# A change to a kernel

A Trainium2 kernel in raw Bass. Each change is traced through the code before it is run; then its result is given, and at the end why.

## The inputs

From the reference program:

~~~python
kernel_name = 'mk_decoder_postln_d1_seqx_r8_5469e0'
~~~

The reference program's inputs, by name, type and shape:

~~~text
x: float32 [16, 64, 512]
ctx_4096: float32 [16, 64, 512]
L0_attn_Wq: float32 [512, 512]
L0_attn_Wk: float32 [512, 128]
L0_attn_Wv: float32 [512, 128]
L0_attn_Wo: float32 [512, 512]
L0_xattn_Wq: float32 [512, 64]
L0_xattn_Wkv: float32 [1024, 64]
L0_xattn_Wout: float32 [64, 512]
L0_xattn_b_out: float32 [64]
L0_xattn_g: float32 [1, 64, 1]
L0_ffn_gate_w: float32 [16, 512]
L0_ffn_bias: float32 [16]
L0_ffn_Wg: float32 [16, 256, 512]
L0_ffn_Wu: float32 [16, 256, 512]
L0_ffn_Wd: float32 [16, 512, 256]
L0_ffn_Sg: float32 [256, 512]
L0_ffn_Su: float32 [256, 512]
L0_ffn_Sd: float32 [512, 256]
~~~

## The kernel

This version passes the check below. Parts that the changes do not touch are left out, as marked.

~~~python
from contextlib import ExitStack
import concourse.bass as bass
import concourse.mybir as mybir
import numpy as np
F32, F16, BF16, U32 = mybir.dt.float32, mybir.dt.float16, mybir.dt.bfloat16, mybir.dt.uint32
ALU = mybir.AluOpType
ACT = mybir.ActivationFunctionType
AX = mybir.AxisListType
B, S, H = 16, 64, 512
PAIRS = B // 2
HC = H // 128
NHQ, NHKV, D = 32, 8, 16
# ... lines 13 to 15 left out
E, TOPK, I = 16, 4, 256
EPS = 1e-5
WS = 64.0
# ... lines 19 to 26 stand in the diff
    return not isinstance(count, int) or count > 0
def decoder_layer(nc, d):
    ctx = ExitStack()
    with ctx:
        def sb(name, shape, dt=F32):
            return ctx.enter_context(nc.sbuf_tensor(name, shape, dt))
# ... lines 33 to 35 left out
        def sem(name):
            return ctx.enter_context(nc.semaphore(name))
        ident = sb("ident", [128, 128])
        eps = sb("eps", [128, 1])
        gbias = sb("gbias", [128, E])
        xres = sb("xres", [128, PAIRS, H])
        xf_h = sb("xf_h", [128, PAIRS, HC, 128], F16)
        xf_l = sb("xf_l", [128, PAIRS, HC, 128], F16)
        score = sb("score", [128, PAIRS, E])
        sh_raw_t = sb("sh_raw", [128, WEXP])
        before = sb("before", [128, E, E])
# ... lines 47 to 115 left out
        st2 = sb_pairs("st2", [128, 6])
        mv2 = sb_pairs("mv2", [128, 2])
        ln2 = sb_pairs("ln2", [128, 1])
# ... lines 119 to 124 stand in the diff
        pk = ctx.enter_context(nc.psum_tensor("pk", [128, 1024], F32))
        px = ctx.enter_context(nc.psum_tensor("px", [128, 1024], F32))
        pgu = pk[:].rearrange("p (i c) -> p i c", i=2)
        py = px[:].rearrange("p (i c) -> p i c", i=2)
        pzt = pf[:, 0:256]
        s_const, s_wraw = sem("s_const"), sem("s_wraw")
        s_setv, s_setp, s_seta = sem("s_setv"), sem("s_setp"), sem("s_seta")
        s_ld_xt, s_ld_x, s_ld_c, s_ld_ct = (sem(n) for n in ("s_ld_xt", "s_ld_x", "s_ld_c", "s_ld_ct"))
        s_xh, s_xl, s_qkv, s_rope, s_vbd = (sem(n) for n in ("s_xh", "s_xl", "s_qkv", "s_rope", "s_vbd"))
        s_qkt, s_qts, s_kbd, s_sc = (sem(n) for n in ("s_qkt", "s_qts", "s_kbd", "s_sc"))
        s_amax, s_asub, s_aexp, s_asum, s_arec = (sem(n) for n in ("s_amax", "s_asub", "s_aexp", "s_asum", "s_arec"))
        s_anorm, s_pt, s_pts, s_pv, s_ot, s_wo = (sem(n) for n in ("s_anorm", "s_pt", "s_pts", "s_pv", "s_ot", "s_wo"))
        s_ln1, s_rs1 = sem("s_ln1"), sem("s_rs1")
        s_ch, s_cl, s_x1h, s_x1l = (sem(n) for n in ("s_ch", "s_cl", "s_x1h", "s_x1l"))
        s_kmm, s_kmax, s_kneg, s_kexp, s_ktr, s_kts = (sem(n) for n in ("s_kmm", "s_kmax", "s_kneg", "s_kexp", "s_ktr", "s_kts"))
        s_kx, s_kxs, s_m, s_krec, s_mts = (sem(n) for n in ("s_kx", "s_kxs", "s_m", "s_krec", "s_mts"))
        s_qmm, s_qmax, s_qsub, s_qexp, s_qsum, s_qrec = (sem(n) for n in ("s_qmm", "s_qmax", "s_qsub", "s_qexp", "s_qsum", "s_qrec"))
        s_qnorm, s_qtr, s_xq = (sem(n) for n in ("s_qnorm", "s_qtr", "s_xq"))
        s_fin, s_oc, s_osq, s_var, s_vln, s_rst = (sem(n) for n in ("s_fin", "s_oc", "s_osq", "s_var", "s_vln", "s_rst"))
# ... lines 144 to 151 stand in the diff
        SETA, SETV = 5, 16
        def walk(eng, attention, iteration):
            attention(0)
            iteration(0, True, True, False)
            iteration(1, True, True, True)
            with eng.Fori(2, PAIRS - 1) as j:
                iteration(j, True, True, True)
            iteration(PAIRS - 1, False, True, True)
# ... lines 160 to 173 left out
        with nc.Block() as block:
            @block.sync
            def _(sp):
# ... lines 177 to 184 left out
                def load_c(j):
                    if due(2 * j):
                        sp.wait_ge(s_cl, 2 * j)
                    sp.dma_start(ctx_st[:], d["ctx"][bass.ds(j, 1)].rearrange("o p h -> (o p) h")).then_inc(s_ld_c, 16)
                def load_ct(j):
                    if due(j):
                        sp.wait_ge(s_kx, j)
                    sp.dma_start(ctxt_st[:], d["ctxt"][bass.ds(j, 1)].rearrange("o p c t -> (o p) c t")).then_inc(s_ld_ct, 16)
                def iteration(j, last):
                    if last < 2:
                        load_xt(j + 2)
                    load_ct(j)
# ... lines 197 to 202 stand in the diff
                for name, tile in CONSTS:
                    sp.dma_start(tile[:], d[name]).then_inc(s_const, 16)
                for name, tile in RAW[1:]:
                    sp.dma_start(tile[:], d[name]).then_inc(s_wraw, 16)
                load_c(0)
# ... lines 208 to 219 stand in the diff
                def qkv(j):
                    pe.wait_ge(s_xh, j + 1)
# ... lines 222 to 367 left out
                def iteration(j, attend, keys, prev):
# ... lines 369 to 423 left out
            def _(act):
# ... lines 425 to 520 left out
                def root_o(j):
                    act.wait_ge(s_var, j + 1)
                    act.activation(ort[:], pf[:], ACT.Ln, bias=eps[:]).then_inc(s_vln, 1)
                    act.wait_ge(s_vln, j + 1)
                    act.activation(ort[:], ort[:], ACT.Exp, scale=-0.5).then_inc(s_rst, 1)
                def root2(j):
# ... lines 527 to 529 left out
                    act.activation(rstd2[:], ln2[:], ACT.Exp, scale=-0.5).then_inc(s_rs2, 1)
                def x2t_hi(j):
                    act.wait_ge(s_x2t, j + 1)
# ... lines 533 to 539 stand in the diff
                    values(j)
                    q_out(j)
# ... lines 542 to 551 left out
                def iteration(j, attend, keys, prev):
# ... lines 553 to 611 left out
            def _(dve):
# ... lines 613 to 727 left out
                def iteration(j, attend, keys, prev):
                    for u in range(8):
                        qj, qu = q_tile(j, u, 0)
                        tj, tu = q_tile(j, u, 1)
                        if u == 0 and prev:
                            k_sums(j - 1)
                        if u == 0 and prev and keys:
                            norm1_stats(j)
                        if u == 1 and prev and keys:
                            norm1(j)
                        if prev:
                            if u == 6:
                                norm2(j - 1)
                            if u == 7:
                                x2t_lo(j - 1)
                        if q_runs(j, u, 1, keys, prev):
                            q_total(tj, tu)
                        if keys:
                            k_max(j, u)
                        if q_runs(j, u, 0, keys, prev):
                            q_max(qj, qu)
                        if prev and u == 2:
                            m_out(j - 1)
                        if attend:
                            if u == 1:
                                rotate(j + 1)
                            if u == 2:
                                key_blocks(j + 1)
                            if u == 3:
                                a_softmax(j + 1, 0)
                            if u == 4:
                                a_total(j + 1, 0)
                                a_softmax(j + 1, 1)
                            if u == 5:
                                a_total(j + 1, 1)
                        if prev and u == 5:
                            norm2_stats(j - 1)
# ... lines 765 to 790 left out
            def _(pool):
# ... lines 792 to 836 left out
                def iteration(j, attend, keys, prev):
                    for u in range(8):
                        tj, tu = q_tile(j, u, 1)
                        if attend and u == 0:
                            split_x(j + 1)
                        if keys and prev:
                            if u == 1:
                                pool.wait_ge(s_cl, 2 * j + 2)
                            if u in (2, 3):
                                if due(2 * j + u - 1):
                                    pool.wait_ge(s_x1l, 2 * j + u - 1)
                        if attend and u == 7:
                            pool.wait_ge(s_cl, 2 * j + 3)
                        if q_runs(j, u, 1, keys, prev):
                            q_norm(tj, tu)
                        if keys and prev:
                            if u < 3:
                                if due(8 * j + u - 2):
                                    pool.wait_ge(s_qnorm, 8 * j + u - 2)
                            if u == 0:
                                split_c(j, 1)
                            if u in (1, 2):
                                split_x1(j, u - 1)
                        if attend:
                            if u in (4, 5):
                                a_norm(j + 1, u - 4)
                            if u == 6:
                                if due(8 * j + u - 2):
                                    pool.wait_ge(s_qnorm, 8 * j + u - 2)
                                split_c(j + 1, 0)
                        if prev and u == 7:
                            keep_x2(j - 1)
                walk(pool, attention, iteration)
        pairs_stack.close()
        w_h = sb("w_h", [128, 2, WEXP], F16)
        w_l = sb("w_l", [128, 2, WEXP], F16)
        sg = sb("sg", [128, 2, I])
        z = sb("z", [128, 2, I])
# ... lines 875 to 889 stand in the diff
        sh_h = sb("sh_h", [128, WEXP], F16)
        sh_l = sb("sh_l", [128, WEXP], F16)
        tri = sb("tri", [128, 128], F16)
        count = sb("count", [128, 128])
        token = sb("token", [128, PAIRS])
# ... lines 895 to 900 stand in the diff
        end = sb("end", [128, E])
        by_pair = sb("by_pair", [128, E])
        pairs_f = sb("pairs_f", [128, 1])
        pairs_i = sb("pairs_i", [128, 1], mybir.dt.int32)
        wk = sb("wk", [128, PAIRS, TOPK])
        posk = sb("posk", [128, PAIRS, TOPK])
        basek = sb("basek", [128, PAIRS, TOPK])
        tile_in = sb("tile_in", [128, PAIRS, TOPK])
        lane = sb("lane", [128, PAIRS, TOPK])
        slot_i = sb("slot_i", [128, PAIRS * TOPK], U32)
# ... lines 911 to 916 stand in the diff
        at_w = sb("at_w", [128, 4], U32)
        at_x = sb("at_x", [128, 4], U32)
        xg = sb("xg", [128, 4, H])
        xg_h = sb("xg_h", [128, 2, HC, 128], F16)
# ... lines 921 to 935 stand in the diff
        def pairs_of_blocks(eng):
            return eng.value_load(pairs_i[0:1, 0:1], min_val=0, max_val=BLOCKS // 4) + BLOCKS // 4
# ... lines 938 to 945 stand in the diff
                n = pairs_of_blocks(sp)
                with sp.Fori(0, n) as p:
                    for q in range(4):
                        sp.wait_ge(s_yo, 4 * p + q + 1)
# ... lines 950 to 999 stand in the diff
                def turn_x(t, bank):
                    for c in range(HC):
                        mm = pe.transpose(pa[:, 512 * bank + 128 * c:512 * bank + 128 * c + 128],
                                          xg[:, t, 128 * c:128 * c + 128], ident[:])
                    mm.then_inc(s_xt, 1)
                def turn_z(q):
                    for c in range(2):
                        mm = pe.transpose(pzt[:, 128 * c:128 * c + 128], z[:, (q + 1) % 2, 128 * c:128 * c + 128], ident[:])
                    mm.then_inc(s_zt, 1)
                def project(q):
                    own = (q - 2) % 4 // 2
# ... lines 1011 to 1015 left out
                def pair(p, first, last):
                    for q in range(4):
# ... lines 1018 to 1040 left out
                        if not (first and q < 2):
# ... lines 1042 to 1044 left out
                            if not (first and q < 4):
                                pe.wait_ge(s_yo, 4 * p + q - 3)
                            project(q)
# ... lines 1048 to 1054 stand in the diff
                with pe.Fori(1, n - 1) as p:
                    pair(p, False, False)
                pair(n - 1, False, True)
# ... lines 1058 to 1060 left out
                pe.wait_ge(s_dnl, 2 * n)
                pe.wait_ge(s_yo, 4 * n - 3)
                project(0)
# ... lines 1064 to 1085 stand in the diff
                def split_dn(s):
                    act.activation(w_h[:, s, GUC:WEXP], dn_raw[:, s], ACT.Copy, scale=WS).then_inc(s_dnh, 1)
                def split_x(q):
                    act.activation(xg_h[:, q % 2].rearrange("p c t -> p (c t)"), pa[:, XT[q % 2]], ACT.Copy).then_inc(s_gxh, 1)
                def turned(q):
                    act.activation(z_h[:, (q + 1) % 2].rearrange("p c t -> p (c t)"), pzt[:], ACT.Copy).then_inc(s_zh, 1)
                def out(q):
                    act.activation(ysb[:, (q + 1) % 2], py[:, (q + 1) % 2, :], ACT.Copy, scale=1 / (WS * ZS)).then_inc(s_yo, 1)
                def pair(p, first, last):
                    for q in range(4):
# ... lines 1096 to 1127 left out
                        if not (first and q < 2):
                            act.wait_ge(s_z, 4 * p + q - 1)
                        act.activation(sg[:, q % 2, :], pgu[:, q % 2, 0:I], ACT.Silu, scale=1 / WS).then_inc(s_sg, 1)
                        if not (first and q < 1):
                            act.wait_ge(s_zt, 4 * p + q)
                            if not (first and q < 3):
                                act.wait_ge(s_y, 4 * p + q - 2)
# ... lines 1135 to 1142 stand in the diff
                split_gu(0, 0)
                split_gu(0, 1)
                pair(0, True, False)
                with act.Fori(1, n - 1) as p:
# ... lines 1147 to 1154 left out
                act.wait_ge(s_sty[0], 32 * n - 16)
                out(1)
# ... lines 1157 to 1162 stand in the diff
                    act.wait_ge(s_rs3, 2 * i + 1)
                    act.activation(rstd3[:, i, :], ln3[:, i, :], ACT.Exp, scale=-0.5).then_inc(s_rs3, 1)
            @block.vector
            def _(dve):
                steps = 0
                def step(ins):
                    nonlocal steps
# ... lines 1170 to 1267 stand in the diff
                def split_gu(s, piece):
                    lo, hi = PIECES[piece]
                    dve.scalar_tensor_tensor(w_l[:, s, lo:hi], gu_raw[:, s, lo:hi], WS, w_h[:, s, lo:hi],
                                             ALU.mult, ALU.subtract).then_inc(s_gul, 1)
                def split_x(q):
                    dve.tensor_tensor(xg_l[:, q % 2].rearrange("p c t -> p (c t)"), pa[:, XT[q % 2]],
                                      xg_h[:, q % 2].rearrange("p c t -> p (c t)"), ALU.subtract).then_inc(s_gxl, 1)
                def turned(q):
                    dve.tensor_tensor(z_l[:, (q + 1) % 2].rearrange("p c t -> p (c t)"), pzt[:],
                                      z_h[:, (q + 1) % 2].rearrange("p c t -> p (c t)"), ALU.subtract).then_inc(s_zl, 1)
# ... lines 1278 to 1305 left out
                with dve.Fori(1, n - 1) as p:
                    pair(p, False, False)
# ... lines 1308 to 1400 stand in the diff
                    pool.indirect_dma_start(yg[:, m % 8], None, y_rows,
                                            bass.IndirectOffsetOnAxis(ap=slot_i[:, m:m + 1], axis=0)).then_inc(s_yg[m % 8], 16)
# ... lines 1403 to 1454 left out
~~~

## The check

Each version is built for the chip and then run in the instruction-level simulator with its race detector on. The run must end, and the outputs must be finite and agree with the reference within bounds. A version can fail by a data race, a semaphore race, a deadlock, NaN or inf, wrong values, a read of memory that it has not written, or a refusal by the build. The simulator fills memory that was never written with NaN and refuses most reads of bytes that still belong to an earlier tile.

## Change 1, to the kernel above

~~~diff
--- before.py
+++ after.py
@@ -19,8 +19,7 @@
 NEG = -1e30
 BLOCKS = B * S * TOPK // 256 + E
 TILES = 2 * BLOCKS
-SEL_STEP, PAIRS_STEP, ONEHOT_STEP, ROWS_STEP, TABLES_STEP = 10, 27, 44, 48, 49
-POS_SLOT = 3
+SEL_STEP, PAIRS_STEP, ROWS_STEP, TABLES_STEP = 9, 24, 28, 43
 WEXP = 2 * I * HC + H * I // 128
 ZS = 16.0
 def due(count):
@@ -119,6 +118,7 @@
         rstd2 = sb_pairs("rstd2", [128, 1])
         x2_st = sb_pairs("x2_st", [128, H])
         sh_raw = sh_raw_t[:]
+        x2_rows = nc.dram_tensor("x2_rows", (B * S, H), F32, kind="Internal").ap()
         y_rows = nc.dram_tensor("y_rows", (TILES * 128, H), F32, kind="Internal").ap()
         pa = ctx.enter_context(nc.psum_tensor("pa", [128, 1536], F32))
         pf = ctx.enter_context(nc.psum_tensor("pf", [128, 512], F32))
@@ -144,8 +144,8 @@
         s_ln2, s_rs2, s_x2st, s_x2t, s_xfh, s_xfl, s_gate, s_score = (
             sem(n) for n in ("s_ln2", "s_rs2", "s_x2st", "s_x2t", "s_xfh", "s_xfl", "s_gate", "s_score"))
         s_y2 = sem("s_y2")
-        s_zero = sem("s_zero")
-        s_out = [sem(f"s_out{i}") for i in range(2)]
+        s_zero, s_ldsh, s_x2w = sem("s_zero"), sem("s_ldsh"), sem("s_x2w")
+        s_out = [sem(f"s_out{i}") for i in range(4)]
         s_route, s_gu, s_sg, s_z, s_zt, s_zh, s_zl, s_y, s_acc = (
             sem(n) for n in ("s_route", "s_gu", "s_sg", "s_z", "s_zt", "s_zh", "s_zl", "s_y", "s_acc"))
         s_stat3, s_rs3, s_norm3 = sem("s_stat3"), sem("s_rs3"), sem("s_norm3")
@@ -197,6 +197,11 @@
                     if last < 3:
                         load_x(j + 1)
                         load_c(j + 1)
+                def store_x2(j):
+                    sp.wait_ge(s_x2st, j + 1)
+                    if due(16 * j):
+                        sp.wait_ge(s_x2w, 16 * j)
+                    sp.dma_start(x2_rows[bass.ds(128 * j, 128)], xres[:, bass.ds(j, 1), :].rearrange("p o h -> p (o h)")).then_inc(s_x2w, 16)
                 for name, tile in RAW[:1]:
                     sp.dma_start(tile[:], d[name]).then_inc(s_wraw, 16)
                 load_xt(0)
@@ -208,12 +213,19 @@
                 load_x(0)
                 load_xt(1)
                 iteration(0, 1)
-                with sp.Fori(1, PAIRS - 2) as j:
+                iteration(1, 1)
+                with sp.Fori(2, PAIRS - 2) as j:
                     iteration(j, 1)
-                iteration(PAIRS - 2, 2)
-                iteration(PAIRS - 1, 3)
+                    store_x2(j - 2)
                 sp.dma_start(y_rows[128 * TILES // 2:].rearrange("(t p) h -> p t h", p=128),
                              zero[:].unsqueeze(1).to_broadcast([128, TILES // 2, H])).then_inc(s_zero, 16)
+                iteration(PAIRS - 2, 2)
+                store_x2(PAIRS - 4)
+                iteration(PAIRS - 1, 3)
+                store_x2(PAIRS - 3)
+                sp.dma_start(sh_raw, d["wsh"]).then_inc(s_ldsh, 16)
+                store_x2(PAIRS - 2)
+                store_x2(PAIRS - 1)
                 sp.wait_ge(s_zero, 16)
             @block.tensor
             def _(pe):
@@ -533,7 +545,7 @@
                     act.activation(xf_h[:, bass.ds(j, 1)].rearrange("p o c t -> p (o c t)"), pf[:], ACT.Copy).then_inc(s_xfh, 1)
                 def score_out(j):
                     act.wait_ge(s_gate, j + 1)
-                    act.activation(score[:, bass.ds(j, 1), :].rearrange("p o e -> p (o e)"), pf[:, 0:E], ACT.Exp,
+                    act.activation(score[:, bass.ds(j, 1), :].rearrange("p o e -> p (o e)"), pf[:, 0:E], ACT.Copy,
                                    scale=-1 / WS).then_inc(s_score, 1)
                 def attention(j):
                     split_x(j)
@@ -875,15 +887,12 @@
         z_h = sb("z_h", [128, 2, 2, 128], F16)
         z_l = sb("z_l", [128, 2, 2, 128], F16)
         sig = sb("sig", [128, PAIRS, E])
-        rank = sb("rank", [128, PAIRS, E])
         total = sb("total", [128, PAIRS])
         st3 = sb("st3", [128, PAIRS, 6])
         mv3 = sb("mv3", [128, PAIRS, 2])
         ln3 = sb("ln3", [128, PAIRS, 1])
         rstd3 = sb("rstd3", [128, PAIRS, 1])
-        y3 = sb("y3", [128, 2, H])
-        cmp_gt = sb("cmp_gt", [128, PAIRS, E, E])
-        cmp_eq = sb("cmp_eq", [128, PAIRS, E, E])
+        y3 = sb("y3", [128, 4, H])
         SLOT, GUC = WEXP // 6, 4 * I * HC // 2
         gu_raw = sb("gu_raw", [128, 2, GUC])
         dn_raw = sb("dn_raw", [128, 2, WEXP - GUC])
@@ -895,6 +904,10 @@
         ones = sb("ones", [128, 128], F16)
         sel = sb("sel", [128, PAIRS, E], F16)
         mask = sb("mask", [128, PAIRS, TOPK, E])
+        top = sb("top", [128, PAIRS, 8])
+        top_e = sb("top_e", [128, PAIRS, 8], U32)
+        top_f = sb("top_f", [128, PAIRS, 8])
+        count_h = sb("count_h", [128, 128], F16)
         pick = sb("pick", [128, PAIRS, TOPK, E])
         blocks = sb("blocks", [128, E])
         begin = sb("begin", [128, E])
@@ -911,6 +924,7 @@
         at_lane = sb("at_lane", [128, PAIRS * TOPK, 128], F16)
         at_tile = sb("at_tile", [128, PAIRS * TOPK, TILES], F16)
         owner = sb("owner", [128, BLOCKS, E])
+        earlier = sb("earlier", [128, E, E])
         row_f = sb("row_f", [128, BLOCKS])
         row_i = sb("row_i", [128, BLOCKS], U32)
         ids = sb("ids", [128, TILES], U32)
@@ -921,15 +935,17 @@
         xg_l = sb("xg_l", [128, 2, HC, 128], F16)
         ysb = sb("ysb", [128, 2, H])
         yg = sb("yg", [128, 8, H])
-        x2_rows = nc.dram_tensor("x2_rows", (B * S, H), F32, kind="Internal").ap()
-        s_ldsh, s_tab, s_x2w, s_shh, s_shl, s_pos, s_ids = (
-            sem(n) for n in ("s_ldsh", "s_tab", "s_x2w", "s_shh", "s_shl", "s_pos", "s_ids"))
+        s_tab, s_sco, s_shh, s_shl, s_pos, s_ids = (
+            sem(n) for n in ("s_tab", "s_sco", "s_shh", "s_shl", "s_pos", "s_ids"))
         h_gu, h_sg, h_z, h_zt, h_zh, h_zl, h_y = (sem(n) for n in ("h_gu", "h_sg", "h_z", "h_zt", "h_zh", "h_zl", "h_y"))
         s_xt, s_gxh, s_gxl, s_guh, s_gul, s_dnh, s_dnl, s_stage, s_yo, s_add = (
             sem(n) for n in ("s_xt", "s_gxh", "s_gxl", "s_guh", "s_gul", "s_dnh", "s_dnl", "s_stage", "s_yo", "s_add"))
         s_ldgu, s_lddn, s_sty = ([sem(f"{n}{i}") for i in range(2)] for n in ("s_ldgu", "s_lddn", "s_sty"))
+        s_max, s_put = sem("s_max"), sem("s_put")
+        s_passed = sem("s_passed")
         s_ldx = [sem(f"s_ldx{i}") for i in range(4)]
         s_yg = [sem(f"s_yg{i}") for i in range(8)]
+        EARLY, LATE = range(0, PAIRS // 2), range(PAIRS // 2, PAIRS)
         SHARED = [(1024 * c, 1024 * (c + 1)) for c in range(3)]
         PIECES = [(0, 512), (512, GUC)]
         XT = [slice(0, 512), slice(512, 1024)]
@@ -938,8 +954,6 @@
         with nc.Block() as block:
             @block.sync
             def _(sp):
-                sp.dma_start(sh_raw, d["wsh"]).then_inc(s_ldsh, 16)
-                sp.dma_start(x2_rows.rearrange("(i p) h -> p i h", p=128), xres[:]).then_inc(s_x2w, 16)
                 for name, tile in (("tri", tri), ("count", count), ("token", token)):
                     sp.dma_start(tile[:], d[name]).then_inc(s_tab, 16)
                 sp.wait_ge(s_route, PAIRS_STEP)
@@ -950,50 +964,51 @@
                         sp.dma_start(y_rows[bass.ds(512 * p + 128 * q, 128)], ysb[:, q % 2]).then_inc(s_sty[q % 2], 16)
                 for i in range(PAIRS):
                     sp.wait_ge(s_norm3, i + 1)
-                    sp.dma_start(d["out"][i], y3[:, i % 2]).then_inc(s_out[i % 2], 16)
+                    sp.dma_start(d["out"][i], y3[:, i % 4]).then_inc(s_out[i % 4], 16)
                 for sent in s_out:
-                    sp.wait_ge(sent, 16 * (PAIRS // 2))
+                    sp.wait_ge(sent, 16 * (PAIRS // 4))
             @block.tensor
             def _(pe):
-                for i in range(PAIRS + 2):
-                    if i < PAIRS:
-                        if i == 0:
-                            pe.wait_ge(s_shl, 3)
-                        if i >= 2:
-                            pe.wait_ge(h_z, i - 1)
-                        for n, (x, w) in enumerate(((xf_h, sh_h), (xf_h, sh_l), (xf_l, sh_h))):
-                            for c in range(HC):
-                                mm = pe.matmul(pgu[:, i % 2, :], x[:, i, c, :], w[:, 512 * c:512 * c + 512],
-                                               start=(n == 0 and c == 0), stop=(n == 2 and c == HC - 1))
-                        mm.then_inc(h_gu, 1)
-                    if 1 <= i <= PAIRS:
-                        pe.wait_ge(h_z, i)
-                        if i >= 2:
+                def shared(tiles):
+                    first, behind = tiles[0], tiles[-1] + 1
+                    for i in range(first, behind + 2):
+                        if i < behind:
+                            if i >= 2:
+                                pe.wait_ge(h_z, i - 1)
+                            for n, (x, w) in enumerate(((xf_h, sh_h), (xf_h, sh_l), (xf_l, sh_h))):
+                                for c in range(HC):
+                                    mm = pe.matmul(pgu[:, i % 2, :], x[:, i, c, :], w[:, 512 * c:512 * c + 512],
+                                                   start=(n == 0 and c == 0), stop=(n == 2 and c == HC - 1))
+                            mm.then_inc(h_gu, 1)
+                        if first < i <= behind:
+                            pe.wait_ge(h_z, i)
+                            if i >= 2:
+                                pe.wait_ge(h_zl, i - 1)
+                            for c in range(2):
+                                mm = pe.transpose(pzt[:, 128 * c:128 * c + 128], z[:, (i - 1) % 2, 128 * c:128 * c + 128], ident[:])
+                            mm.then_inc(h_zt, 1)
+                        if i >= first + 2:
                             pe.wait_ge(h_zl, i - 1)
-                        for c in range(2):
-                            mm = pe.transpose(pzt[:, 128 * c:128 * c + 128], z[:, (i - 1) % 2, 128 * c:128 * c + 128], ident[:])
-                        mm.then_inc(h_zt, 1)
-                    if i >= 2:
-                        pe.wait_ge(h_zl, i - 1)
-                        if i >= 4:
-                            pe.wait_ge(s_acc, i - 3)
-                        for n, (x, w) in enumerate(((z_h, sh_h), (z_h, sh_l), (z_l, sh_h))):
-                            for c in range(2):
-                                mm = pe.matmul(py[:, i % 2, :], x[:, i % 2, c, :], w[:, 2048 + 512 * c:2560 + 512 * c],
-                                               start=(n == 0 and c == 0), stop=(n == 2 and c == 1))
-                        mm.then_inc(h_y, 1)
-                    if i == POS_SLOT:
-                        pe.wait_ge(s_tab, 48)
-                        pe.wait_ge(s_route, SEL_STEP)
-                        pe.matmul(pa[:, 0:128], tri[:], sel[:].rearrange("p i e -> p (i e)"), start=True, stop=False)
-                        for k in range(1, PAIRS):
-                            pe.matmul(pa[:, 16 * k:128], ones[:], sel[:, 0:PAIRS - k, :].rearrange("p i e -> p (i e)"),
-                                      start=False, stop=(k == PAIRS - 1))
-                        for k in range(PAIRS):
-                            mm = pe.matmul(pa[:, 512:512 + E], ones[:], sel[:, k, :], start=(k == 0), stop=(k == PAIRS - 1))
-                        mm.then_inc(s_pos, 1)
-                pe.wait_ge(s_route, ONEHOT_STEP)
+                            if i >= 4:
+                                pe.wait_ge(s_acc, i - 3)
+                            for n, (x, w) in enumerate(((z_h, sh_h), (z_h, sh_l), (z_l, sh_h))):
+                                for c in range(2):
+                                    mm = pe.matmul(py[:, i % 2, :], x[:, i % 2, c, :], w[:, 2048 + 512 * c:2560 + 512 * c],
+                                                   start=(n == 0 and c == 0), stop=(n == 2 and c == 1))
+                            mm.then_inc(h_y, 1)
+                pe.wait_ge(s_tab, 48)
+                pe.wait_ge(s_route, SEL_STEP)
+                pe.matmul(pa[:, 0:128], tri[:], sel[:].rearrange("p i e -> p (i e)"), start=True, stop=False)
+                for k in range(1, PAIRS):
+                    pe.matmul(pa[:, 16 * k:128], ones[:], sel[:, 0:PAIRS - k, :].rearrange("p i e -> p (i e)"),
+                              start=False, stop=(k == PAIRS - 1))
+                for k in range(PAIRS):
+                    mm = pe.matmul(pa[:, 512:512 + E], ones[:], sel[:, k, :], start=(k == 0), stop=(k == PAIRS - 1))
+                mm.then_inc(s_pos, 1)
+                pe.wait_ge(s_shl, 3)
+                shared(EARLY)
                 for k in range(PAIRS * TOPK):
+                    pe.wait_ge(s_put, 2 * k + 2)
                     mm = pe.matmul(pa[:, 1024:1024 + TILES], at_lane[:, k, :], at_tile[:, k, :],
                                    start=(k == 0), stop=(k == PAIRS * TOPK - 1))
                 mm.then_inc(s_ids, 1)
@@ -1048,7 +1063,7 @@
                 pe.wait_ge(s_route, PAIRS_STEP)
                 n = pairs_of_blocks(pe)
                 pe.wait_ge(s_route, TABLES_STEP)
-                pe.wait_ge(s_acc, PAIRS)
+                pe.wait_ge(s_acc, len(EARLY))
                 pe.wait_ge(s_ldx[0], 16)
                 turn_x(0, 0)
                 pair(0, True, False)
@@ -1064,22 +1079,29 @@
                 pe.wait_ge(s_zl, 4 * n)
                 pe.wait_ge(s_yo, 4 * n - 2)
                 project(1)
+                pe.wait_ge(s_yo, 4 * n)
+                shared(LATE)
             @block.scalar
             def _(act):
+                act.wait_ge(s_route, 2)
+                act.activation(score[:], score[:], ACT.Exp).then_inc(s_sco, 1)
                 act.wait_ge(s_ldsh, 16)
                 for lo, hi in SHARED:
                     act.activation(sh_h[:, lo:hi], sh_raw[:, lo:hi], ACT.Copy, scale=WS).then_inc(s_shh, 1)
-                for i in range(PAIRS + 1):
-                    if i < PAIRS:
-                        act.wait_ge(h_gu, i + 1)
-                        if i >= 2:
-                            act.wait_ge(h_z, i - 1)
-                        act.activation(sg[:, i % 2, :], pgu[:, i % 2, 0:I], ACT.Silu, scale=1 / WS).then_inc(h_sg, 1)
-                    if i >= 1:
-                        act.wait_ge(h_zt, i)
-                        if i >= 3:
-                            act.wait_ge(h_y, i - 2)
-                        act.activation(z_h[:, (i - 1) % 2].rearrange("p c t -> p (c t)"), pzt[:], ACT.Copy).then_inc(h_zh, 1)
+                def shared(tiles):
+                    first, behind = tiles[0], tiles[-1] + 1
+                    for i in range(first, behind + 1):
+                        if i < behind:
+                            act.wait_ge(h_gu, i + 1)
+                            if i >= 2:
+                                act.wait_ge(h_z, i - 1)
+                            act.activation(sg[:, i % 2, :], pgu[:, i % 2, 0:I], ACT.Silu, scale=1 / WS).then_inc(h_sg, 1)
+                        if i > first:
+                            act.wait_ge(h_zt, i)
+                            if i >= 3:
+                                act.wait_ge(h_y, i - 2)
+                            act.activation(z_h[:, (i - 1) % 2].rearrange("p c t -> p (c t)"), pzt[:], ACT.Copy).then_inc(h_zh, 1)
+                shared(EARLY)
                 def split_gu(s, piece):
                     lo, hi = PIECES[piece]
                     act.activation(w_h[:, s, lo:hi], gu_raw[:, s, lo:hi], ACT.Copy, scale=WS).then_inc(s_guh, 1)
@@ -1135,8 +1157,8 @@
                             turned(q)
                 act.wait_ge(s_route, PAIRS_STEP)
                 n = pairs_of_blocks(act)
-                act.wait_ge(h_z, PAIRS)
-                act.wait_ge(h_y, PAIRS)
+                act.wait_ge(h_z, len(EARLY))
+                act.wait_ge(h_y, len(EARLY))
                 act.wait_ge(s_xt, 1)
                 split_x(0)
                 act.wait_ge(s_ldgu[0], 16)
@@ -1157,6 +1179,7 @@
                 act.wait_ge(s_y, 4 * n)
                 act.wait_ge(s_sty[1], 32 * n - 16)
                 out(2)
+                shared(LATE)
                 for i in range(PAIRS):
                     act.wait_ge(s_stat3, 2 * i + 2)
                     act.activation(ln3[:, i, :], mv3[:, i, 1:2], ACT.Ln, bias=eps[:]).then_inc(s_rs3, 1)
@@ -1170,98 +1193,93 @@
                     ins.then_inc(s_route, 1)
                     steps += 1
                     dve.wait_ge(s_route, steps)
-                four = [128, PAIRS, E, E]
-                other, own = sig[:].unsqueeze(2).to_broadcast(four), sig[:].unsqueeze(3).to_broadcast(four)
                 choices = [128, PAIRS, TOPK, E]
                 def route(part):
                     if part == 0:
+                        step(dve.tensor_scalar(score[:], score[:], 88.0, None, ALU.min))
+                        dve.wait_ge(s_sco, 1)
                         step(dve.tensor_scalar(sig[:], score[:], 1.0, None, ALU.add))
                         step(dve.reciprocal(sig[:], sig[:]))
                         step(dve.tensor_tensor(sig[:], sig[:], gbias[:].unsqueeze(1).to_broadcast([128, PAIRS, E]), ALU.add))
-                        step(dve.tensor_tensor(cmp_gt[:], other, own, ALU.is_gt))
+                        for i in range(PAIRS):
+                            dve.max(top[:, i], sig[:, i]).then_inc(s_max, 1)
+                        for i in range(PAIRS):
+                            dve.wait_ge(s_max, i + 1)
+                            dve.max_index(top_e[:, i], top[:, i], sig[:, i]).then_inc(s_max, 1)
+                        dve.wait_ge(s_max, 2 * PAIRS)
+                        step(dve.tensor_copy(top_f[:], top_e[:]))
+                        dve.wait_ge(s_tab, 48)
+                        step(dve.tensor_tensor(mask[:], top_f[:, :, 0:TOPK].unsqueeze(3).to_broadcast(choices),
+                                               count[:, 0:E].unsqueeze(1).unsqueeze(2).to_broadcast(choices), ALU.is_equal))
+                        step(dve.tensor_tensor(pick[:, :, 0:2, :], mask[:, :, 0:2, :], mask[:, :, 2:4, :], ALU.add))
+                        step(dve.tensor_tensor(sel[:], pick[:, :, 0, :], pick[:, :, 1, :], ALU.add))
+                        assert steps == SEL_STEP
                     if part == 1:
-                        step(dve.tensor_tensor(cmp_eq[:], other, own, ALU.is_equal))
-                        step(dve.tensor_tensor(cmp_eq[:], cmp_eq[:], before[:].unsqueeze(1).to_broadcast(four), ALU.mult))
-                    if part == 2:
-                        step(dve.tensor_tensor(cmp_gt[:], cmp_gt[:], cmp_eq[:], ALU.add))
-                        step(dve.tensor_reduce(rank[:], cmp_gt[:], AX.X, ALU.add))
-                        step(dve.tensor_scalar(sel[:], rank[:], TOPK - 0.5, None, ALU.is_lt))
-                        assert steps == SEL_STEP
-                    if part == 3:
-                        dve.wait_ge(s_tab, 48)
-                        step(dve.tensor_tensor(mask[:], rank[:].unsqueeze(2).to_broadcast(choices),
-                                               count[:, 0:TOPK].unsqueeze(1).unsqueeze(3).to_broadcast(choices), ALU.is_equal))
-                        step(dve.tensor_tensor(pick[:], mask[:], sig[:].unsqueeze(2).to_broadcast(choices), ALU.mult))
-                        step(dve.tensor_reduce(wk[:], pick[:], AX.X, ALU.add))
-                        step(dve.tensor_reduce(total[:], wk[:], AX.X, ALU.add))
+                        step(dve.tensor_reduce(total[:], top[:, :, 0:TOPK], AX.X, ALU.add))
                         step(dve.tensor_scalar(total[:], total[:], 1e-20, None, ALU.add))
                         step(dve.reciprocal(total[:], total[:]))
-                        step(dve.tensor_tensor(wk[:], wk[:], total[:].unsqueeze(2).to_broadcast([128, PAIRS, TOPK]), ALU.mult))
-                    if part == 4:
+                        step(dve.tensor_tensor(wk[:], top[:, :, 0:TOPK], total[:].unsqueeze(2).to_broadcast([128, PAIRS, TOPK]), ALU.mult))
+                        step(dve.tensor_copy(count_h[:], count[:]))
                         dve.wait_ge(s_pos, 1)
                         step(dve.tensor_scalar(blocks[:], pa[:, 512:512 + E], 0.5, None, ALU.is_gt))
                         for k in range(1, B * S // 256):
                             step(dve.scalar_tensor_tensor(blocks[:], pa[:, 512:512 + E], 256.0 * k + 0.5, blocks[:], ALU.is_gt, ALU.add))
-                        step(dve.tensor_tensor(cmp_gt[:, 0], before[:], blocks[:].unsqueeze(1).to_broadcast([128, E, E]), ALU.mult))
-                        step(dve.tensor_reduce(begin[:], cmp_gt[:, 0], AX.X, ALU.add))
+                        step(dve.tensor_tensor(earlier[:], before[:], blocks[:].unsqueeze(1).to_broadcast([128, E, E]), ALU.mult))
+                        step(dve.tensor_reduce(begin[:], earlier[:], AX.X, ALU.add))
                         step(dve.tensor_tensor(end[:], begin[:], blocks[:], ALU.add))
                         step(dve.tensor_scalar(by_pair[:], count[:, 0:E], 2.0, end[:, E - 1:E], ALU.mult, ALU.is_lt))
                         step(dve.tensor_reduce(pairs_f[:], by_pair[:], AX.X, ALU.add))
                         step(dve.tensor_scalar(pairs_i[:], pairs_f[:], -BLOCKS / 4, None, ALU.add))
                         assert steps == PAIRS_STEP
-                    if part == 5:
+                        step(dve.tensor_tensor(owner[:], end[:].unsqueeze(1).to_broadcast([128, BLOCKS, E]),
+                                               count[:, 0:BLOCKS].unsqueeze(2).to_broadcast([128, BLOCKS, E]), ALU.is_le))
+                        step(dve.tensor_reduce(row_f[:], owner[:], AX.X, ALU.add))
+                        step(dve.tensor_scalar(row_f[:], row_f[:], E - 1.0, 128.0, ALU.min, ALU.mult))
+                        step(dve.tensor_scalar(row_i[:], row_f[:], token[:, 0:1], None, ALU.add))
+                        assert steps == ROWS_STEP
+                    if part == 2:
                         step(dve.tensor_tensor(pick[:], mask[:], pa[:, 0:128].rearrange("p (i e) -> p i e", e=E).unsqueeze(2).to_broadcast(choices), ALU.mult))
                         step(dve.tensor_reduce(posk[:], pick[:], AX.X, ALU.add))
                         step(dve.tensor_tensor(pick[:], mask[:], begin[:].unsqueeze(1).unsqueeze(2).to_broadcast(choices), ALU.mult))
                         step(dve.tensor_reduce(basek[:], pick[:], AX.X, ALU.add))
-                    if part == 6:
+                    if part == 3:
                         step(dve.scalar_tensor_tensor(slot_i[:].rearrange("p (i k) -> p i k", k=TOPK), basek[:], 256.0, posk[:], ALU.mult, ALU.add))
                         step(dve.tensor_scalar(tile_in[:], posk[:], 127.5, None, ALU.is_gt))
                         for k in range(2, PAIRS):
                             step(dve.scalar_tensor_tensor(tile_in[:], posk[:], 128.0 * k - 0.5, tile_in[:], ALU.is_gt, ALU.add))
                         step(dve.scalar_tensor_tensor(lane[:], tile_in[:], -128.0, posk[:], ALU.mult, ALU.add))
                         step(dve.scalar_tensor_tensor(tile_in[:], basek[:], 2.0, tile_in[:], ALU.mult, ALU.add))
-                    if part == 7:
-                        n = PAIRS * TOPK
-                        step(dve.tensor_tensor(at_lane[:], count[:].unsqueeze(1).to_broadcast([128, n, 128]),
-                                               lane[:].rearrange("p i k -> p (i k)").unsqueeze(2).to_broadcast([128, n, 128]), ALU.is_equal))
-                    if part == 8:
-                        n = PAIRS * TOPK
-                        step(dve.tensor_tensor(at_tile[:], count[:, 0:TILES].unsqueeze(1).to_broadcast([128, n, TILES]),
-                                               tile_in[:].rearrange("p i k -> p (i k)").unsqueeze(2).to_broadcast([128, n, TILES]), ALU.is_equal))
-                        step(dve.tensor_tensor(at_tile[:].rearrange("p (i k) t -> p i (k t)", k=TOPK),
-                                               at_tile[:].rearrange("p (i k) t -> p i (k t)", k=TOPK),
-                                               token[:].unsqueeze(2).to_broadcast([128, PAIRS, TOPK * TILES]), ALU.mult))
-                        assert steps == ONEHOT_STEP
-                    if part == 9:
-                        step(dve.tensor_tensor(owner[:], end[:].unsqueeze(1).to_broadcast([128, BLOCKS, E]),
-                                               count[:, 0:BLOCKS].unsqueeze(2).to_broadcast([128, BLOCKS, E]), ALU.is_le))
-                        step(dve.tensor_reduce(row_f[:], owner[:], AX.X, ALU.add))
-                        step(dve.tensor_scalar(row_f[:], row_f[:], E - 1.0, 128.0, ALU.min, ALU.mult))
-                        step(dve.tensor_scalar(row_i[:], row_f[:], token[:, 0:1], None, ALU.add))
-                        assert steps == ROWS_STEP
+                    if part == 4:
+                        for m in range(PAIRS * TOPK):
+                            i, k = m // TOPK, m % TOPK
+                            dve.tensor_scalar(at_lane[:, m], count_h[:], lane[:, i, k:k + 1], None, ALU.is_equal).then_inc(s_put, 1)
+                            dve.tensor_scalar(at_tile[:, m], count_h[:, 0:TILES], tile_in[:, i, k:k + 1], token[:, i:i + 1],
+                                              ALU.is_equal, ALU.mult).then_inc(s_put, 1)
                 step(dve.memset(ones[:], 1.0))
+                route(0)
                 for c, (lo, hi) in enumerate(SHARED):
                     dve.wait_ge(s_shh, c + 1)
                     dve.scalar_tensor_tensor(sh_l[:, lo:hi], sh_raw[:, lo:hi], WS, sh_h[:, lo:hi],
                                              ALU.mult, ALU.subtract).then_inc(s_shl, 1)
-                for i in range(PAIRS + 2):
-                    if i < PAIRS:
+                def shared(i, first, behind):
+                    if i < behind:
                         dve.wait_ge(h_sg, i + 1)
                         if i >= 2:
                             dve.wait_ge(h_zt, i - 1)
                         dve.scalar_tensor_tensor(z[:, i % 2, :], pgu[:, i % 2, I:2 * I], ZS / WS, sg[:, i % 2, :],
                                                  ALU.mult, ALU.mult).then_inc(h_z, 1)
-                    if 1 <= i <= PAIRS:
+                    if first < i <= behind:
                         dve.wait_ge(h_zh, i)
                         dve.tensor_tensor(z_l[:, (i - 1) % 2].rearrange("p c t -> p (c t)"), pzt[:],
                                           z_h[:, (i - 1) % 2].rearrange("p c t -> p (c t)"), ALU.subtract).then_inc(h_zl, 1)
-                    if i >= 2:
+                    if i >= first + 2:
                         dve.wait_ge(h_y, i - 1)
-                        dve.wait_ge(s_x2w, 16)
                         dve.scalar_tensor_tensor(xres[:, i - 2, :], py[:, i % 2, :], 1 / (WS * ZS), xres[:, i - 2, :],
                                                  ALU.mult, ALU.add).then_inc(s_acc, 1)
-                    route(i)
+                for part in range(len(EARLY) + 2):
+                    shared(part, 0, len(EARLY))
+                    if part < 4:
+                        route(1 + part)
                 dve.wait_ge(s_ids, 1)
                 step(dve.tensor_copy(ids[:], pa[:, 1024:1024 + TILES]))
                 assert steps == TABLES_STEP
@@ -1308,93 +1326,97 @@
                 pair(n - 1, False, True)
                 dve.wait_ge(s_zh, 4 * n)
                 turned(0)
+                def norm3(t):
+                    dve.wait_ge(s_rs3, 2 * t + 2)
+                    if t >= 4:
+                        dve.wait_ge(s_out[t % 4], 16)
+                    dve.tensor_scalar(y3[:, t % 4], xres[:, t, :], mv3[:, t, 0:1], rstd3[:, t, :],
+                                      ALU.subtract, ALU.mult).then_inc(s_norm3, 1)
+                shared(len(EARLY), len(EARLY), PAIRS)
                 for i in range(PAIRS):
+                    if len(EARLY) + 1 + i < PAIRS + 2:
+                        shared(len(EARLY) + 1 + i, len(EARLY), PAIRS)
                     for k in range(TOPK):
                         m = TOPK * i + k
                         dve.wait_ge(s_yg[m % 8], 16 * (m // 8) + 16)
                         if k > 0:
                             dve.wait_ge(s_add, m)
+                        else:
+                            dve.wait_ge(s_acc, i + 1)
                         dve.scalar_tensor_tensor(xres[:, i, :], yg[:, m % 8], wk[:, i, k:k + 1], xres[:, i, :],
                                                  ALU.mult, ALU.add).then_inc(s_add, 1)
                     dve.wait_ge(s_add, TOPK * i + TOPK)
                     dve.bn_stats(st3[:, i, :], xres[:, i, :]).then_inc(s_stat3, 1)
                     dve.wait_ge(s_stat3, 2 * i + 1)
                     dve.bn_aggr(mv3[:, i, :], st3[:, i, :]).then_inc(s_stat3, 1)
-                    if i >= 1:
-                        t = i - 1
-                        dve.wait_ge(s_rs3, 2 * t + 2)
-                        if t >= 2:
-                            dve.wait_ge(s_out[t % 2], 16 * (t // 2))
-                        dve.tensor_scalar(y3[:, t % 2], xres[:, t, :], mv3[:, t, 0:1], rstd3[:, t, :],
-                                          ALU.subtract, ALU.mult).then_inc(s_norm3, 1)
-                t = PAIRS - 1
-                dve.wait_ge(s_rs3, 2 * t + 2)
-                dve.wait_ge(s_out[t % 2], 16 * (t // 2))
-                dve.tensor_scalar(y3[:, t % 2], xres[:, t, :], mv3[:, t, 0:1], rstd3[:, t, :],
-                                  ALU.subtract, ALU.mult).then_inc(s_norm3, 1)
+                    if i >= len(EARLY) + 1:
+                        norm3(2 * (i - len(EARLY) - 1))
+                        norm3(2 * (i - len(EARLY) - 1) + 1)
+                norm3(PAIRS - 2)
+                norm3(PAIRS - 1)
             @block.gpsimd
             def _(pool):
                 def load_x(t, q, count):
                     pool.tensor_copy(at_x[:, q:q + 1], ids[:, bass.ds(t, 1)]).then_inc(s_stage, 1)
-                    pool.wait_ge(s_x2w, 16)
                     pool.wait_ge(s_stage, count + 1)
+                    pool.sem_inc(s_passed, 1)
                     pool.indirect_dma_start(xg[:, q], None, x2_rows, bass.IndirectOffsetOnAxis(ap=at_x[:, q:q + 1], axis=0)).then_inc(s_ldx[q], 16)
                 def load_gu(b, s, count):
                     pool.tensor_copy(at_w[:, s:s + 1], row_i[:, bass.ds(b, 1)]).then_inc(s_stage, 1)
-                    pool.wait_ge(s_route, ROWS_STEP)
                     pool.wait_ge(s_stage, count + 1)
+                    pool.sem_inc(s_passed, 1)
                     pool.indirect_dma_start(gu_raw[:, s], None, d["wgu"], bass.IndirectOffsetOnAxis(ap=at_w[:, s:s + 1], axis=0)).then_inc(s_ldgu[s], 16)
                 def load_dn(b, s, count):
                     pool.tensor_copy(at_w[:, 2 + s:3 + s], row_i[:, bass.ds(b, 1)]).then_inc(s_stage, 1)
-                    pool.wait_ge(s_route, ROWS_STEP)
                     pool.wait_ge(s_stage, count + 1)
+                    pool.sem_inc(s_passed, 1)
                     pool.indirect_dma_start(dn_raw[:, s], None, d["wdn"], bass.IndirectOffsetOnAxis(ap=at_w[:, 2 + s:3 + s], axis=0)).then_inc(s_lddn[s], 16)
                 pool.wait_ge(s_route, ROWS_STEP)
                 load_gu(0, 0, 0)
                 load_dn(0, 0, 1)
                 load_gu(1, 1, 2)
-                pool.wait_ge(s_x2w, 16)
+                pool.wait_ge(s_x2w, 16 * PAIRS)
                 pool.wait_ge(s_route, TABLES_STEP)
                 load_x(0, 0, 3)
                 load_x(1, 1, 4)
                 load_x(2, 2, 5)
                 load_dn(1, 1, 6)
                 def pair(p, first):
-                    pool.wait_ge(s_route, ROWS_STEP)
                     pool.wait_ge(s_gul, 4 * p + 2)
+                    pool.sem_inc(s_passed, 1)
                     load_gu(2 * p + 2, 0, 8 * p + 7)
-                    pool.wait_ge(s_route, TABLES_STEP)
                     if not first:
                         pool.wait_ge(s_xt, 4 * p)
+                        pool.sem_inc(s_passed, 1)
                     load_x(4 * p + 3, 3, 8 * p + 8)
-                    pool.wait_ge(s_route, ROWS_STEP)
                     pool.wait_ge(s_dnl, 2 * p + 1)
+                    pool.sem_inc(s_passed, 1)
                     load_dn(2 * p + 2, 0, 8 * p + 9)
-                    pool.wait_ge(s_route, TABLES_STEP)
                     pool.wait_ge(s_xt, 4 * p + 1)
+                    pool.sem_inc(s_passed, 1)
                     load_x(4 * p + 4, 0, 8 * p + 10)
-                    pool.wait_ge(s_route, ROWS_STEP)
                     pool.wait_ge(s_gul, 4 * p + 4)
+                    pool.sem_inc(s_passed, 1)
                     load_gu(2 * p + 3, 1, 8 * p + 11)
-                    pool.wait_ge(s_route, TABLES_STEP)
                     pool.wait_ge(s_xt, 4 * p + 2)
+                    pool.sem_inc(s_passed, 1)
                     load_x(4 * p + 5, 1, 8 * p + 12)
-                    pool.wait_ge(s_route, ROWS_STEP)
                     pool.wait_ge(s_dnl, 2 * p + 2)
+                    pool.sem_inc(s_passed, 1)
                     load_dn(2 * p + 3, 1, 8 * p + 13)
-                    pool.wait_ge(s_route, TABLES_STEP)
                     pool.wait_ge(s_xt, 4 * p + 3)
+                    pool.sem_inc(s_passed, 1)
                     load_x(4 * p + 6, 2, 8 * p + 14)
                 n = pairs_of_blocks(pool)
                 pair(0, True)
                 with pool.Fori(1, n - 1) as p:
                     pair(p, False)
-                pool.wait_ge(s_route, TABLES_STEP)
                 pool.wait_ge(s_xt, 4 * n - 4)
+                pool.sem_inc(s_passed, 1)
                 load_x(4 * n - 1, 3, 8 * n - 1)
-                pool.wait_ge(s_route, TABLES_STEP)
                 for sent in s_sty:
                     pool.wait_ge(sent, 32 * n)
+                    pool.sem_inc(s_passed, 1)
                 for m in range(PAIRS * TOPK):
                     if m >= 8:
                         pool.wait_ge(s_add, m - 7)
~~~

### Trace

1. The diff, in order.
- Constants: SEL 9, PAIRS 24, ROWS 28, TABLES 43.
- `x2_rows` is declared earlier. `s_ldsh`, `s_x2w` move up; `s_out` grows to 4.
- SP, first block: `store_x2` per pair, the zero fill moved earlier, and the `sh_raw` load moved in.
- `score_out` uses Copy instead of Exp.
- Buffers: `rank`, `cmp_gt`, `cmp_eq` go; `y3` has 4 slots; `top`, `top_e`, `top_f`, `count_h`, `earlier` are new. New semaphores are `s_sco`, `s_max`, `s_put`, `s_passed`.
- PE, ACT, DVE: the shared expert is split into EARLY (0..3) and LATE (4..7, after the expert loop). Routing uses max and max_index.
- DVE tail: LATE, the gather adds and norm3 are interleaved.
- Pool: repeated `s_route` waits go; `s_passed` increments appear.

2. Do the step asserts hold? The memset is 1. Part 0 adds min 2, add 3, reciprocal 4, bias 5, `top_f` 6, mask 7, pick 8, sel 9. Part 1 adds total 10, 11, 12, `wk` 13, `count_h` 14, blocks 15 and 16..18 (k=1..3), earlier 19, begin 20, end 21, by_pair 22, pairs_f 23, pairs_i 24, then owner to `row_i` 28. Part 2 ends at 32. Part 3: 33, 34, six more to 40, lane 41, tile_in 42. `ids` is 43. All four constants agree.

3. Score path. Copy with `scale=-1 / WS` stores the negated logit. DVE clamps at 88 as step 2, ACT waits `s_route` 2, runs Exp in place and increments `s_sco`, and DVE waits for it. exp(88) is about 1.7e38, finite in fp32, so `1+x` and the reciprocal stay finite. The sigmoid is unchanged.

4. Top-k. `dve.max(top[:, i], sig[:, i])` reads 16 values and writes 8. Eight maxes raise `s_max` to 8, and max_index i waits for i+1, which only max i on the same in-order engine can supply. The wait for 16 precedes the `top_f` copy. `mask` compares the index with `count[:, 0:E]` after `s_tab` 48. Weights come from `top`, biased as `sig` was before. `pick` halves are written before `sel` reads them, each behind a step wait. Legal and equivalent.

5. One-hot tables. For m=0, `at_lane` and `at_tile` take `s_put` to 2, and PE waits `2 * k + 2` = 2. For m=31 it is 64 and 64. Both pointer scalars of `at_tile` are F32, the same dtype, as the Trainium skill's VectorE page requires of two scalars. Tokens up to 1023 are exact in F16. `count_h` is written at step 14, before part 4.

6. PSUM at the start. The position matmuls write banks 0 and 1 of `pa`, and DVE reads after `s_pos`. EARLY uses `pk`, `pf`, `px`. `ids` goes to bank 2. `turn_x(0, 0)` rewrites bank 0 only after TABLES_STEP, so DVE's reads of banks 0 and 1 are over. No bank collision.

7. EARLY by hand. PE i=0..5, ACT i=0..4, DVE parts 0..5. At i=4 PE waits `h_z` 4, `h_zl` 3, `s_acc` 1 and writes py bank 0. At i=5 it waits `h_zl` 4 and `s_acc` 2. DVE part 5 waits `h_y` 4 and brings `s_acc` to 4. PE's `len(EARLY)` wait and ACT's `h_z`/`h_y` 4 match. Route 1 waits `s_pos`, issued before `shared` on PE, so no cycle there.

8. LATE by hand; are stale counts dangerous? At i=4 PE waits `h_z` 3, already met, and writes pgu bank 0. What frees it is `pe.wait_ge(s_yo, 4 * n)`: the last output implies all earlier gate and z reads. At i=5, `h_zl` 4 is stale, but `pe.wait_ge(s_zl, 4 * n)` frees pzt; `h_z` 5 is real. At i=6 and 7, `s_acc` 3 and 4 are stale and py is free by `s_yo`. At i=8, `s_acc` 5 is the accumulation of tile 4, the previous user of that bank. ACT at i=5 and 6 has stale `h_y` 3 and 4, yet `h_zt` 5 comes after PE's last project. DVE at i=4 has stale `h_zt` 3, but `h_sg` 5 comes after `s_yo` 4n. Ordered.

9. DVE tail. `shared(4)` runs first, then trips i=0..4 run shared 5..9. Trip 0 adds to `xres[0]` behind `s_acc` 1; trip 4 needs `s_acc` 5, met in trip 1; trip 7 needs 8, met in trip 4. Does ACT's norm work wait on DVE while DVE waits on it? ACT finishes LATE once DVE has done trip 3, and norm3 starts only at i=5. Calls are (0,1), (2,3), (4,5), then 6, 7. norm3(4) waits `s_out[0]` 16, a store SP issues after `s_norm3` 1. The final SP waits are 32 on four semaphores with two stores each. No cycle.

10. `store_x2`. SP trips j=2..5 store 0..3, then 4, 5, 6, 7. Each after the first waits `16 * j`, so only one DMA is in flight on `s_x2w`. Store j-2 needs compute iteration j-1, whose loads SP issued in its own iteration j-1: no deadlock. The removed DVE wait on `s_x2w` guarded `xres`. Store 7 is issued only after 112, so stores 0..6 are complete before SP leaves the block, covering EARLY's writes to `xres` 0..3. Store 7 is covered by Pool's `16 * PAIRS`, then gathers, PE and the expert chain before LATE writes `xres` 7.

11. Does `s_x2st` mark the write of `xres`, or only of `x2_st`? The bodies of `norm2` and `keep_x2` are left out. The earlier block-end barrier hid this question. Unresolved, a possible race.

12. The `sh_raw` load now lands in the first block. Whether `sh_raw_t` carries other first-block data, such as `zero` or staging, stands in left-out lines. It is allocated outside the pairs stack, and the load follows `s_x2st` 6. ACT waits `s_ldsh` 16 before reading. Unresolved as well.

13. Pool. `row_i` needs ROWS 28 and `ids` TABLES 43, both waited once before the first loads; program order carries them on. Each gather in `load_x`, `load_gu` and `load_dn` still waits for its own `s_stage` count, which the Trainium skill's GPSIMD page wants, since consecutive Pool instructions are no barrier. `s_passed` has no waiter. SBUF shrinks: 16 KiB of compares leave and about 6 KiB arrive.

14. Weighing. Every printed handoff closes. The riskiest new access is the `store_x2` read of `xres` during the first block, resting on `sp.wait_ge(s_x2st, j + 1)`; the early `sh_raw` load is second. If either fails, it would show as a data race. The forecast is a pass.

Verdict before the run: it passes the check (chance of passing: 68 in 100).

### Result

The version passed the check.

## Why change 1 passed

A near version deadlocked:

~~~text
DeadlockException: Deadlock detected!
simulate(): machine quiescent with 6 timeline(s) still parked — deadlock:
  Core 0: DVE waits for ACT, ACT waits for PE, PE waits for DVE.
  The program has branches, so an instruction said to be still to come may never run.
  Core 0: DVE is stuck at I-4773 (TensorScalarPtr, kernel.py:1351): s_rs3 (Sem185) is 0 and must be >= 2. ACT I-4299 (Activation, kernel.py:1185) would add 1, but comes 3 instructions after I-4296, where ACT is stuck; 15 more instructions would add to it.
[cut]
~~~

From that version to this one (the hunks that bear on the fault; 3 others are left out):

~~~diff
--- before.py
+++ after.py
@@ -1327,4 +1327,10 @@
                 dve.wait_ge(s_zh, 4 * n)
                 turned(0)
+                def norm3(t):
+                    dve.wait_ge(s_rs3, 2 * t + 2)
+                    if t >= 4:
+                        dve.wait_ge(s_out[t % 4], 16)
+                    dve.tensor_scalar(y3[:, t % 4], xres[:, t, :], mv3[:, t, 0:1], rstd3[:, t, :],
+                                      ALU.subtract, ALU.mult).then_inc(s_norm3, 1)
                 shared(len(EARLY), len(EARLY), PAIRS)
                 for i in range(PAIRS):
@@ -1344,16 +1350,9 @@
                     dve.wait_ge(s_stat3, 2 * i + 1)
                     dve.bn_aggr(mv3[:, i, :], st3[:, i, :]).then_inc(s_stat3, 1)
-                    if i >= 1:
-                        t = i - 1
-                        dve.wait_ge(s_rs3, 2 * t + 2)
-                        if t >= 2:
-                            dve.wait_ge(s_out[t % 2], 16 * (t // 2))
-                        dve.tensor_scalar(y3[:, t % 2], xres[:, t, :], mv3[:, t, 0:1], rstd3[:, t, :],
-                                          ALU.subtract, ALU.mult).then_inc(s_norm3, 1)
-                t = PAIRS - 1
-                dve.wait_ge(s_rs3, 2 * t + 2)
-                dve.wait_ge(s_out[t % 2], 16 * (t // 2))
-                dve.tensor_scalar(y3[:, t % 2], xres[:, t, :], mv3[:, t, 0:1], rstd3[:, t, :],
-                                  ALU.subtract, ALU.mult).then_inc(s_norm3, 1)
+                    if i >= len(EARLY) + 1:
+                        norm3(2 * (i - len(EARLY) - 1))
+                        norm3(2 * (i - len(EARLY) - 1) + 1)
+                norm3(PAIRS - 2)
+                norm3(PAIRS - 1)
             @block.gpsimd
             def _(pool):
~~~

The delicate place is the tail where DVE interleaves LATE with the norm. ACT runs all of `shared(LATE)` before its first `s_rs3` increment, so DVE must not wait on `s_rs3` until it has given PE and ACT what LATE needs.

In the near version, `if i >= 1:` puts `dve.wait_ge(s_rs3, 2 * t + 2)` with t = 0 in trip 1. By then DVE has run `shared` for 4, 5 and 6, so `h_z` is 7. PE at i = 8 waits for `h_z` 8, and ACT at i = 8 waits for `h_zt` 8. DVE would supply `h_z` 8 in trip 2 but is parked first. The message prints that ring, with `s_rs3` 0 and needing 2; 1 + 15 missing increments are two for each of 8 pairs. That I-4296 is the `h_zt` wait's activation is likely, since the message does not name its semaphore.

Here `if i >= len(EARLY) + 1:` moves the first `norm3` to trip 5. The `shared` calls 7, 8 and 9 run in trips 2, 3 and 4, so ACT can leave LATE. `norm3` waits for a slot only from t = 4. The rule comes from the code's wait graph, and the message confirms it.

The trace in hindsight. The forecast was right. Step 9 decided it: it asked whether ACT's norm work and DVE wait on each other, and placed `norm3` from i = 5.

Step 9 is false in "ACT finishes LATE once DVE has done trip 3". ACT's last LATE activation needs `h_zt` 8, which PE gives after `h_z` 8 and `h_zl` 7. Both come from `shared(7)` in trip 2, and `shared(8)` in trip 3 itself waits for `h_zh` 8.

Steps 11 and 12 rested on left-out lines. The result settles both doubts for the simulator's race detector: no race was found on the early `xres` reads or the `sh_raw` load. A chip run was not run.

To carry over. When a producer engine finishes a whole phase before its first increment of a semaphore, and the consumer interleaves that phase with its waits, count in which trip the consumer supplies the phase's last input, and check that the first wait comes later.
